# Masked mean of gathered item embeddings, projected to item logits with bias

A Trainium2 kernel in raw Bass, and a series of changes to it. Each change is traced through the code, then its result is given.

For each tile of 128 users, DVE turns the ids into keys, extracts the 40 largest in rounds of eight, and Pool gathers the first 36 rows in nine chunks of four into four `rows` buffers that ACT has zeroed. DVE adds the chunks, folds them into `total`, runs a branch for users with more than 36 valid ids, and scales by the reciprocal count. PE transposes each mean, ACT and DVE split means and weights into high and low float32r parts, and PE multiplies them over 61 staggered blocks of 500 items into six PSUM banks. DVE adds the bias, which PE spreads over partitions and ACT copies out, and SP loads weights and stores results. Ordering between engines comes from explicit semaphores, and within an engine from these and its queue order.

## The reference

~~~python
import numpy as np
import jax
import jax.numpy as jnp
def _softmax(x, axis=-1):
    return jax.nn.softmax(x, axis=axis)
def _gelu(x):
    return jax.nn.gelu(x, approximate=True)
def _silu(x):
    return jax.nn.silu(x)
def _sigmoid(x):
    return jax.nn.sigmoid(x)
def _layernorm(x, axis=-1, eps=1e-05):
    m = jnp.mean(x, axis=axis, keepdims=True)
    v = jnp.var(x, axis=axis, keepdims=True)
    return (x - m) / jnp.sqrt(v + eps)
def _scatter_add(tgt, idx, src, axis=0):
    return tgt.at[idx].add(src)
def _segment_sum(src, seg, n):
    return jax.ops.segment_sum(src, seg, n)
kernel_name = 'mk_rec_standalone_d1_rec_r8_a6f00c'
def setup_inputs(seed: int=0):
    np.random.seed(seed)
    _w = jnp.asarray
    def _rec_inputs():
        import jax
        import jax.numpy as jnp
        _rk = jax.random.key(seed)
        r_sequence_ids = jax.random.randint(jax.random.fold_in(_rk, 1), (1024, 200), 35, 109962, jnp.int32)
        return r_sequence_ids
    r_sequence_ids = _rec_inputs()
    def _L0_rec_setup():
        import jax, jax.numpy as jnp
        import numpy as np
        N_ITEMS = 12500
        HIDDEN = 512
        BATCH = 64
        SEQ = 200
        key = jax.random.key(seed)
        k1, k2, k3 = jax.random.split(key, 3)
        sequence_ids = jax.random.randint(k1, (BATCH, SEQ), 0, 13750, dtype=jnp.int64 if jax.config.jax_enable_x64 else jnp.int32)
        emb_table = jax.random.normal(k2, (N_ITEMS, HIDDEN), dtype=jnp.float32) * 0.02
        proj_w = jax.random.normal(k3, (HIDDEN, N_ITEMS), dtype=jnp.float32) * 0.02
        proj_b = jnp.zeros((N_ITEMS,), dtype=jnp.float32)
        return {'sequence_ids': sequence_ids, 'emb_table': emb_table, 'proj_w': proj_w, 'proj_b': proj_b}
    _L0_rec_all = _L0_rec_setup()
    _L0_rec_in = {k: v for k, v in _L0_rec_all.items() if k in ('emb_table', 'proj_w', 'proj_b')}
    del _L0_rec_all
    return {'r_sequence_ids': r_sequence_ids, 'L0_rec_emb_table': _L0_rec_in['emb_table'], 'L0_rec_proj_w': _L0_rec_in['proj_w'], 'L0_rec_proj_b': _L0_rec_in['proj_b']}
def reference(r_sequence_ids, L0_rec_emb_table, L0_rec_proj_w, L0_rec_proj_b):
    import jax
    import jax.numpy as jnp
    def _L0_rec_ref(sequence_ids, emb_table, proj_w, proj_b):
        import jax, jax.numpy as jnp
        import numpy as np
        N_ITEMS = 12500
        HIDDEN = 512
        BATCH = 64
        SEQ = 200
        valid = sequence_ids < emb_table.shape[0]
        safe_ids = jnp.where(valid, sequence_ids, 0)
        seq_emb = emb_table[safe_ids]
        seq_emb = seq_emb * valid[..., None].astype(seq_emb.dtype)
        denom = jnp.maximum(valid.sum(axis=1, keepdims=True).astype(seq_emb.dtype), 1.0)
        user_repr = seq_emb.sum(axis=1) / denom
        logits = user_repr @ proj_w + proj_b
        return logits
    y = _L0_rec_ref(r_sequence_ids, L0_rec_emb_table, L0_rec_proj_w, L0_rec_proj_b)
    return y
_drawn_inputs = setup_inputs
def setup_inputs(seed=0):
    import zlib
    import numpy as np
    out = dict(_drawn_inputs(seed))
    spreads = {'L0_rec_proj_b': (0.0, 0.1)}
    factors = {'L0_rec_emb_table': 2.918, 'L0_rec_proj_w': 2.914}
    for name, (base, spread) in spreads.items():
        noise = np.random.default_rng([zlib.crc32(name.encode()), seed]).standard_normal(out[name].shape)
        drawn = base * np.exp(spread * noise) if base else spread * noise
        out[name] = jnp.asarray(drawn.astype(out[name].dtype))
    for name, factor in factors.items():
        out[name] = (out[name] * factor).astype(out[name].dtype)
    return out
~~~

## The kernel

This version passes the check below.

~~~python
import concourse.bass as bass
from concourse import mybir
from contextlib import ExitStack
def mean_embedding_projection(nc, ids, table, proj, bias, out, FAST=36,
                              JOIN=(0, 6, 11, 16, 21, 26, 31, 36)):
    F32, F32R, BF16 = mybir.dt.float32, mybir.dt.float32r, mybir.dt.bfloat16
    I32, U32 = mybir.dt.int32, mybir.dt.uint32
    ALU, ACT, AX = mybir.AluOpType, mybir.ActivationFunctionType, mybir.AxisListType
    P = 128
    USERS, SEQ = ids.shape
    ITEMS, HID = table.shape
    TILES = USERS // P
    K = HID // P
    TOP = 8
    BW = 500
    NB = ITEMS // BW
    CH = 4
    BACK = 2
    TURNS = TOP // BACK
    LISTED = -(-FAST // TOP) * TOP
    PARTS = FAST // CH
    CHUNKS = PARTS * TILES
    BLOCKS = JOIN[-1] + NB
    RAW, SPLIT, BIAS, STAGE, ROWS, LISTS = 2, 4, 3, 2, 4, 2
    POOL_TILES = 4
    BANKS = 6
    LEAD_W = 5
    LEAD_BIAS = 2
    PART_AT = (0, 32, 64)
    BIAS_ROWS = PART_AT[-1] + NB
    LEAD_LOW = SPLIT - 1
    MORE = -(-(SEQ - FAST) // TOP)
    AGAIN = LISTED - FAST
    KEY_OPS = 4
    SORT_OPS = KEY_OPS + 2 * (LISTED // TOP)
    assert NB <= PART_AT[1] and BIAS_ROWS <= P
    assert CH == 4 and PARTS >= 3 and NB * BW == ITEMS and PARTS * CH == FAST and TOP % CH == 0 and PARTS * POOL_TILES % ROWS == 0
    assert len(JOIN) == TILES and JOIN[0] == 0 and TILES % POOL_TILES == 0 and POOL_TILES % LISTS == 0
    def tiles(q):
        here = [t for t in range(TILES) if JOIN[t] <= q < JOIN[t] + NB]
        return here[0], len(here)
    def after_block(q):
        return sum(tiles(x)[1] for x in range(q + 1))
    most_tiles = max(tiles(q)[1] for q in range(BLOCKS))
    def due(q):
        def step(c):
            t, j = divmod(c, PARTS)
            return max(0, JOIN[t - 1] - 2 - (j + 1) * (JOIN[t - 1] - JOIN[t]) // PARTS)
        return [c for c in range(PARTS, CHUNKS) if step(c) == q]
    assert sorted(sum(map(due, range(BLOCKS)), [])) == list(range(PARTS, CHUNKS))
    def gathered(c):
        return CH * (c // ROWS + 1)
    w_view = proj.rearrange("(k p) n -> p k n", p=P)
    out_view = out.rearrange("(m p) n -> p m n", p=P)
    ids_view = ids.rearrange("(m p) s -> p m s", p=P)
    bias_view = bias.rearrange("(b n) -> b n", n=BW)
    ctx = ExitStack()
    with ctx:
        def sb(name, shape, dt):
            return ctx.enter_context(nc.sbuf_tensor(name, shape, dt))
        def sem(name):
            return ctx.enter_context(nc.semaphore(name))
        ids_sb = sb("ids_sb", [P, TILES, SEQ], I32)
        shift = sb("shift", [P, SEQ], F32)
        key = sb("key", [P, SEQ], F32)
        top = sb("top", [P, LISTED], F32)
        index = sb("index", [P, LISTS, LISTED], U32)
        count = sb("count", [P, TILES], F32)
        count1 = sb("count1", [P, TILES], F32)
        inv_count = sb("inv_count", [P, TILES], F32)
        limit = sb("limit", [P, MORE], I32)
        over = sb("over", [P, TILES, MORE], F32)
        ones = sb("ones", [P, 1], F32)
        zero = sb("zero", [P, 1], F32)
        hit = sb("hit", [1, TILES, MORE], F32)
        rounds_f = sb("rounds_f", [1, 2 * TILES], F32)
        need = sb("need", [1, 2 * TILES], I32)
        rows = sb("rows", [P, ROWS, CH, HID], F32)
        sums = sb("sums", [P, CH, HID], F32)
        total = sb("total", [P, HID], F32)
        mean = sb("mean", [P, HID], F32)
        ident = sb("ident", [P, P], F32)
        mean_hi = sb("mean_hi", [P, TILES, K * P], F32R)
        mean_lo = sb("mean_lo", [P, TILES, K * P], F32R)
        fb_key = sb("fb_key", [P, SEQ + AGAIN], F32)
        fb_top = sb("fb_top", [P, TOP], F32)
        fb_index = sb("fb_index", [P, TOP], U32)
        fb_rows = sb("fb_rows", [P, BACK + 1, HID], F32)
        w_raw = sb("w_raw", [P, RAW, K, BW], F32)
        w_hi = sb("w_hi", [P, SPLIT, K, BW], F32R)
        w_lo = sb("w_lo", [P, SPLIT, K, BW], F32R)
        bias_raw = sb("bias_raw", [BIAS_ROWS, BW], F32)
        bias_parts = sb("bias_parts", [BIAS_ROWS, BW], BF16)
        pick = sb("pick", [BIAS_ROWS, NB], BF16)
        bias_sb = sb("bias_sb", [P, BIAS, BW], F32)
        stage = sb("stage", [P, STAGE, most_tiles, BW], F32)
        valid = stage[:, 0].rearrange("p m n -> p (m n)")[:, 0:TILES * SEQ].rearrange("p (t s) -> p t s", t=TILES)
        acc = ctx.enter_context(nc.psum_tensor("acc", [P, BANKS, 512], F32))
        turned = ctx.enter_context(nc.psum_tensor("turned", [P, K * P], F32))
        overs = turned[0:1]
        spread = ctx.enter_context(nc.psum_tensor("spread", [P, 512], F32))
        s_ids0 = sem("first_ids_loaded")
        s_ids = sem("ids_loaded")
        s_const = sem("constants_set")
        s_ident = sem("identity_built")
        s_sort = sem("sort_steps")
        s_index = sem("index_ready")
        s_count = sem("count_steps")
        s_overs = sem("overs_summed")
        s_need = sem("needs_ready")
        s_zeroed = sem("chunks_zeroed")
        s_rows = [sem(f"rows_gathered{i}") for i in range(ROWS)]
        s_summed = sem("chunks_summed")
        s_folded = sem("sums_folded")
        s_mean = sem("means_ready")
        s_turned = sem("means_turned")
        s_mean_hi = sem("mean_hi_ready")
        s_mean_lo = sem("mean_lo_ready")
        s_fb = [sem(f"branch_steps{t}") for t in range(TILES)]
        s_fb_go = sem("branch_index_ready")
        s_fb_rows = sem("branch_rows_gathered")
        s_pool_passed = sem("pool_passed")
        s_dve_passed = sem("dve_passed")
        s_raw = [sem(f"w_loaded{i}") for i in range(RAW)]
        s_bias_zero = sem("bias_rows_zeroed")
        s_bias_raw = sem("bias_loaded")
        s_bias_hi = sem("bias_high_ready")
        s_bias_parts = sem("bias_split_steps")
        s_pick = sem("pick_steps")
        s_spread = sem("bias_spread")
        s_bias = sem("bias_ready")
        s_w_hi = sem("w_hi_ready")
        s_w_lo = sem("w_lo_ready")
        s_product = sem("products_done")
        s_moved = sem("banks_freed")
        s_stored = [sem(f"stored{i}") for i in range(STAGE)]
        block = ctx.enter_context(nc.Block())
        def further(engine, t):
            return (engine.value_load(need[0:1, bass.ds(t + TILES, 1)], min_val=0, max_val=MORE),
                    engine.value_load(need[0:1, bass.ds(t, 1)], min_val=0, max_val=MORE * TILES))
        @block.sync
        def _(sp):
            def load_w(q):
                if q >= RAW:
                    sp.wait_ge(s_w_lo, q - RAW + 1)
                sp.dma_start(w_raw[:, q % RAW], w_view[:, :, bass.ts(q % NB, BW)]).then_inc(s_raw[q % RAW], 16)
            sp.dma_start(ids_sb[:, 0], ids_view[:, 0]).then_inc(s_ids0, 16)
            sp.dma_start(ids_sb[:, 1:], ids_view[:, 1:]).then_inc(s_ids, 16)
            sp.wait_ge(s_bias_zero, 1)
            for at in PART_AT:
                sp.dma_start(bias_raw[at:at + NB], bias_view).then_inc(s_bias_raw, 16)
            for q in range(LEAD_W):
                load_w(q)
            for q in range(BLOCKS):
                if q + LEAD_W < BLOCKS:
                    load_w(q + LEAD_W)
                first, n = tiles(q)
                sp.wait_ge(s_moved, BANKS + after_block(q))
                sp.dma_start(out_view[:, first:first + n, bass.ts(q % NB, BW)],
                             stage[:, q % STAGE, 0:n]).then_inc(s_stored[q % STAGE], 16)
            for i in range(STAGE):
                sp.wait_ge(s_stored[i], 16 * len(range(i, BLOCKS, STAGE)))
        @block.gpsimd
        def _(pool):
            def alone():
                pool.sem_inc(s_pool_passed, 1)
            pool.memset(ident[:], 0.0).then_inc(s_ident, 1)
            pool.wait_ge(s_ident, 1)
            pool.affine_select(out=ident[:], in_=ident[:], compare_op=ALU.not_equal, fill=1.0, base=0,
                               pattern=[[-1, P]], channel_multiplier=1).then_inc(s_ident, 1)
            pool.iota(limit[:], pattern=[[TOP, MORE]], base=FAST, channel_multiplier=0).then_inc(s_ident, 1)
            def gather(dst, column):
                return pool.indirect_dma_start(
                    out=dst, out_offset=None, in_=table,
                    in_offset=bass.IndirectOffsetOnAxis(ap=column, axis=0),
                    bounds_check=ITEMS - 1, oob_is_err=False)
            with pool.Fori(0, TILES // POOL_TILES) as i:
                for tt in range(POOL_TILES):
                    t = POOL_TILES * i + tt
                    for j in range(PARTS):
                        buf = (PARTS * tt + j) % ROWS
                        if CH * j % TOP == 0:
                            pool.wait_ge(s_index, LISTED // TOP * t + (CH * j // TOP + 1))
                        pool.wait_ge(s_zeroed, PARTS * t + (j + 1))
                        alone()
                        for c in range(CH):
                            gather(rows[:, buf, c, :], index[:, tt % LISTS, CH * j + c:CH * j + c + 1]).then_inc(
                                s_rows[buf], 16)
                    pool.wait_ge(s_need, 1)
                    rounds, rounds_before = further(pool, t)
                    with pool.If(rounds > 0):
                        with pool.Fori(0, rounds) as r:
                            for turn in range(TURNS):
                                pool.wait_ge(s_fb_go, TURNS * (rounds_before + r) + (turn + 1))
                                alone()
                                for c in range(BACK):
                                    gather(fb_rows[:, c, :], fb_index[:, BACK * turn + c:BACK * turn + c + 1]).then_inc(
                                        s_fb_rows, 16)
        @block.scalar
        def _(act):
            def clear(c):
                if c >= ROWS:
                    act.wait_ge(s_summed, c - ROWS + 1)
                nc.scalar.activation(rows[:, c % ROWS].rearrange("p c d -> p (c d)"),
                                     zero[:, 0:1].to_broadcast([P, CH * HID]), ACT.Copy).then_inc(s_zeroed, 1)
            def w_high(q):
                if q >= SPLIT:
                    act.wait_ge(s_product, after_block(q - SPLIT))
                act.wait_ge(s_raw[q % RAW], 16 * (q // RAW + 1))
                nc.scalar.activation(w_hi[:, q % SPLIT], w_raw[:, q % RAW], ACT.Copy).then_inc(s_w_hi, 1)
            def mean_high(t):
                act.wait_ge(s_turned, t + 1)
                nc.scalar.activation(mean_hi[:, t], turned[:], ACT.Copy).then_inc(s_mean_hi, 1)
            def bias_copy(q):
                act.wait_ge(s_spread, q + 1)
                if q >= BIAS:
                    act.wait_ge(s_moved, BANKS + after_block(q - BIAS))
                nc.scalar.activation(bias_sb[:, q % BIAS], spread[:, 0:BW], ACT.Copy).then_inc(s_bias, 1)
            act.wait_ge(s_const, 1)
            for c in range(ROWS):
                clear(c)
            act.wait_ge(s_bias_raw, 16 * len(PART_AT))
            nc.scalar.activation(bias_parts[:], bias_raw[:], ACT.Copy).then_inc(s_bias_hi, 1)
            for q in range(RAW):
                w_high(q)
            for c in range(PARTS):
                clear(c + ROWS)
                if RAW <= c + 1 < SPLIT:
                    w_high(c + 1)
                if c < LEAD_BIAS:
                    bias_copy(c)
            mean_high(0)
            for q in range(BLOCKS):
                if q + LEAD_BIAS < BLOCKS:
                    bias_copy(q + LEAD_BIAS)
                for c in due(q):
                    if c + ROWS < CHUNKS:
                        clear(c + ROWS)
                if q + SPLIT < BLOCKS:
                    w_high(q + SPLIT)
                if q + 2 in JOIN:
                    mean_high(JOIN.index(q + 2))
        @block.vector
        def _(dve):
            def alone():
                dve.sem_inc(s_dve_passed, 1)
            def keys(dst, t, step, at):
                dve.tensor_scalar(shift[:], ids_sb[:, t], 0.0, float(ITEMS), ALU.is_lt, ALU.mult).then_inc(step, 1)
                dve.wait_ge(step, at + 1)
                dve.tensor_tensor(dst, shift[:], ids_sb[:, t], ALU.add).then_inc(step, 1)
                dve.wait_ge(step, at + 2)
                dve.tensor_scalar(dst, dst, 0.0, -1.0, ALU.max, ALU.mult).then_inc(step, 1)
                dve.wait_ge(step, at + 3)
                dve.tensor_scalar(dst, dst, float(ITEMS), 0.0, ALU.add, ALU.max).then_inc(step, 1)
                dve.wait_ge(step, at + 4)
            def sort(t):
                at = SORT_OPS * t
                keys(key[:], t, s_sort, at)
                for r in range(LISTED // TOP):
                    eight = top[:, TOP * r:TOP * (r + 1)]
                    dve.max(eight, key[:]).then_inc(s_sort, 1)
                    dve.wait_ge(s_sort, at + KEY_OPS + 2 * r + 1)
                    dve.tensor_scalar(index[:, t % LISTS, TOP * r:TOP * (r + 1)], eight, -1.0, float(ITEMS),
                                      ALU.mult, ALU.add).then_inc(s_index, 1)
                    dve.match_replace(key[:], eight, key[:], -1.0).then_inc(s_sort, 1)
                    dve.wait_ge(s_sort, at + KEY_OPS + 2 * r + 2)
            def add_chunk(c):
                t, j = divmod(c, PARTS)
                if j == 0:
                    return
                if j == 1:
                    dve.wait_ge(s_rows[(c - 1) % ROWS], 16 * gathered(c - 1))
                else:
                    dve.wait_ge(s_summed, c)
                dve.wait_ge(s_rows[c % ROWS], 16 * gathered(c))
                dve.tensor_tensor(sums[:], rows[:, (c - 1) % ROWS] if j == 1 else sums[:], rows[:, c % ROWS],
                                  ALU.add).then_inc(s_summed, 2 if j == 1 else 1)
                if j == PARTS - 1:
                    half = CH // 2
                    dve.wait_ge(s_summed, c + 1)
                    dve.tensor_tensor(sums[:, 0:half], sums[:, 0:half], sums[:, half:], ALU.add).then_inc(s_folded, 1)
                    dve.wait_ge(s_folded, 2 * t + 1)
                    dve.tensor_tensor(total[:], sums[:, 0], sums[:, 1], ALU.add).then_inc(s_folded, 1)
            def mean_of(t):
                dve.wait_ge(s_folded, 2 * (t + 1))
                rounds, rounds_before = further(dve, t)
                with dve.If(rounds > 0):
                    keys(fb_key[:, 0:SEQ], t, s_fb[t], 0)
                    at = KEY_OPS
                    for r in range(LISTED // TOP):
                        dve.max(fb_top[:], fb_key[:, 0:SEQ]).then_inc(s_fb[t], 1)
                        dve.wait_ge(s_fb[t], at + 2 * r + 1)
                        dve.match_replace(fb_key[:, 0:SEQ], fb_top[:], fb_key[:, 0:SEQ], -1.0).then_inc(s_fb[t], 1)
                        dve.wait_ge(s_fb[t], at + 2 * r + 2)
                    at += 2 * (LISTED // TOP) + 1
                    dve.tensor_copy(fb_key[:, SEQ:], fb_top[:, TOP - AGAIN:]).then_inc(s_fb[t], 1)
                    dve.wait_ge(s_fb[t], at)
                    per_round = 2 * TURNS + 2
                    with dve.Fori(0, rounds) as r:
                        step = per_round * r + at
                        dve.max(fb_top[:], fb_key[:]).then_inc(s_fb[t], 1)
                        dve.wait_ge(s_fb[t], step + 1)
                        alone()
                        dve.match_replace(fb_key[:], fb_top[:], fb_key[:], -1.0).then_inc(s_fb[t], 1)
                        dve.tensor_scalar(fb_index[:], fb_top[:], -1.0, float(ITEMS), ALU.mult, ALU.add)
                        for turn in range(TURNS):
                            dve.memset(fb_rows[:, 0:BACK, :], 0.0).then_inc(s_fb_go, 1)
                            done = TURNS * (rounds_before + r) + (turn + 1)
                            dve.wait_ge(s_fb_rows, 16 * BACK * done)
                            dve.tensor_reduce(fb_rows[:, BACK, :],
                                              fb_rows[:, 0:BACK, :].rearrange("p c d -> p d c"),
                                              AX.X, ALU.add).then_inc(s_fb[t], 1)
                            dve.wait_ge(s_fb[t], step + (2 + 2 * turn + 1))
                            dve.tensor_tensor(total[:], total[:], fb_rows[:, BACK, :], ALU.add).then_inc(s_fb[t], 1)
                            dve.wait_ge(s_fb[t], step + (2 + 2 * turn + 2))
                            alone()
                dve.tensor_scalar(mean[:], total[:], inv_count[:, t:t + 1], None, ALU.mult).then_inc(s_mean, 1)
            def mean_low(t):
                dve.wait_ge(s_mean_hi, t + 1)
                dve.tensor_tensor(mean_lo[:, t], turned[:], mean_hi[:, t].bitcast(F32), ALU.subtract).then_inc(
                    s_mean_lo, 1)
            def w_low(q):
                dve.wait_ge(s_w_hi, q + 1)
                dve.tensor_tensor(w_lo[:, q % SPLIT], w_raw[:, q % RAW], w_hi[:, q % SPLIT].bitcast(F32),
                                  ALU.subtract).then_inc(s_w_lo, 1)
            def move_out(q):
                first, n = tiles(q)
                dve.wait_ge(s_bias, q + 1)
                if q >= STAGE:
                    dve.wait_ge(s_stored[q % STAGE], 16 * (q // STAGE))
                for r in range(after_block(q) - n, after_block(q)):
                    m = r - (after_block(q) - n)
                    dve.wait_ge(s_product, r + 1)
                    dve.tensor_tensor(stage[:, q % STAGE, m], acc[:, r % BANKS, 0:BW],
                                      bias_sb[:, q % BIAS], ALU.add).then_inc(s_moved, 1)
            dve.memset(zero[:], 0.0).then_inc(s_const, 1)
            dve.memset(bias_raw[:], 0.0).then_inc(s_bias_zero, 1)
            dve.memset(ones[:], 1.0).then_inc(s_moved, BANKS)
            dve.wait_ge(s_ids0, 16)
            sort(0)
            dve.wait_ge(s_ident, 2)
            low, lowest = (slice(at, at + NB) for at in PART_AT[1:])
            dve.tensor_tensor(pick[:], ident[0:BIAS_ROWS, 0:NB], ident[0:BIAS_ROWS, low], ALU.add).then_inc(s_pick, 1)
            dve.wait_ge(s_pick, 1)
            dve.tensor_tensor(pick[:], pick[:], ident[0:BIAS_ROWS, lowest], ALU.add).then_inc(s_pick, 1)
            dve.wait_ge(s_bias_hi, 1)
            dve.tensor_tensor(bias_parts[low], bias_raw[low], bias_parts[low], ALU.subtract)
            dve.tensor_tensor(bias_raw[lowest], bias_raw[lowest], bias_parts[lowest], ALU.subtract).then_inc(s_bias_parts, 1)
            dve.wait_ge(s_bias_parts, 1)
            dve.tensor_copy(bias_parts[lowest], bias_raw[lowest]).then_inc(s_bias_parts, 1)
            dve.wait_ge(s_bias_parts, 2)
            dve.tensor_tensor(bias_parts[lowest], bias_raw[lowest], bias_parts[lowest], ALU.subtract).then_inc(
                s_bias_parts, 1)
            dve.wait_ge(s_ids, 16)
            sort(1)
            dve.tensor_scalar(valid, ids_sb[:], float(ITEMS), None, ALU.is_lt).then_inc(s_count, 1)
            dve.wait_ge(s_count, 1)
            dve.tensor_reduce(count[:], valid, AX.X, ALU.add).then_inc(s_count, 1)
            dve.wait_ge(s_count, 2)
            dve.wait_ge(s_ident, 3)
            dve.tensor_tensor(over[:], count[:].rearrange("p (t o) -> p t o", o=1).to_broadcast([P, TILES, MORE]),
                              limit[:].rearrange("p (o r) -> p o r", o=1).to_broadcast([P, TILES, MORE]),
                              ALU.is_gt).then_inc(s_count, 1)
            dve.tensor_scalar(count1[:], count[:], 1.0, None, ALU.max).then_inc(s_count, 1)
            dve.wait_ge(s_count, 4)
            dve.reciprocal(inv_count[:], count1[:]).then_inc(s_count, 1)
            add_chunk(0)
            w_low(0)
            dve.wait_ge(s_count, 5)
            dve.wait_ge(s_overs, 1)
            dve.tensor_scalar(hit[:].rearrange("o t r -> o (t r)"), overs[0:1, 0:TILES * MORE], 1.0, None,
                              ALU.min).then_inc(s_count, 1)
            dve.wait_ge(s_count, 6)
            dve.memset(rounds_f[:, 0:1], 0.0)
            for t in range(1, TILES):
                dve.tensor_reduce(rounds_f[:, t:t + 1], hit[:, 0:t].rearrange("o t r -> o (t r)"), AX.X, ALU.add)
            dve.tensor_reduce(rounds_f[:, TILES:], hit[:], AX.X, ALU.add).then_inc(s_count, 1)
            dve.wait_ge(s_count, 7)
            dve.tensor_copy(need[:], rounds_f[:]).then_inc(s_need, 1)
            dve.wait_ge(s_need, 1)
            for c in range(1, PARTS):
                add_chunk(c)
                if c < LEAD_LOW:
                    w_low(c)
            mean_of(0)
            mean_low(0)
            for q in range(BLOCKS):
                for c in due(q):
                    add_chunk(c)
                    if c % PARTS == 0 and c // PARTS + 1 < TILES:
                        sort(c // PARTS + 1)
                if q + 2 in JOIN:
                    mean_of(JOIN.index(q + 2))
                if q + LEAD_LOW < BLOCKS:
                    w_low(q + LEAD_LOW)
                move_out(q)
                if q + 2 in JOIN:
                    mean_low(JOIN.index(q + 2))
        @block.tensor
        def _(pe):
            def turn(t):
                pe.wait_ge(s_mean, t + 1)
                if t:
                    pe.wait_ge(s_mean_lo, t)
                for k in range(K):
                    last = nc.tensor.transpose(turned[:, k * P:(k + 1) * P], mean[:, k * P:(k + 1) * P], ident[:])
                last.then_inc(s_turned, 1)
            def spread_bias(q, j):
                if q:
                    pe.wait_ge(s_bias, j + q)
                block = (j + q) % NB
                nc.tensor.matmul(spread[:, 0:BW], pick[:, bass.ds(block, 1)].to_broadcast([BIAS_ROWS, P]), bias_parts[:],
                                 start=True, stop=True).then_inc(s_spread, 1)
            def products(q, j):
                first, n = tiles(q)
                if q + LEAD_BIAS < BLOCKS:
                    spread_bias(q + LEAD_BIAS, j)
                pe.wait_ge(s_w_lo, j + (q + 1))
                buf = (j + q) % SPLIT
                for m in range(n):
                    r = j * n + (after_block(q) - n + m)
                    pe.wait_ge(s_moved, r + 1)
                    bank = acc[:, bass.ds(r % BANKS, 1), 0:BW].rearrange("p o n -> p (o n)")
                    for k in range(K):
                        hi, lo = (x[:, first + m, k * P:(k + 1) * P] for x in (mean_hi, mean_lo))
                        high, low = (x[:, bass.ds(buf, 1), k].rearrange("p o n -> p (o n)") for x in (w_hi, w_lo))
                        nc.tensor.matmul(bank, hi, high, start=k == 0, stop=False)
                        nc.tensor.matmul(bank, hi, low, start=False, stop=False)
                        last = nc.tensor.matmul(bank, lo, high, start=False, stop=k == K - 1)
                    last.then_inc(s_product, 1)
            pe.wait_ge(s_count, 3)
            pe.wait_ge(s_moved, BANKS)
            nc.tensor.matmul(overs[0:1, 0:TILES * MORE], ones[:], over[:].rearrange("p t r -> p (t r)"),
                             start=True, stop=True).then_inc(s_overs, 1)
            pe.wait_ge(s_pick, 2)
            pe.wait_ge(s_bias_parts, 3)
            for q in range(LEAD_BIAS):
                spread_bias(q, 0)
            pe.wait_ge(s_ident, 2)
            turn(0)
            q = 0
            while q < BLOCKS:
                first, n = tiles(q)
                pe.wait_ge(s_mean_lo, first + n)
                if q + 1 in JOIN:
                    turn(JOIN.index(q + 1))
                run = 1
                while q + run < BLOCKS and tiles(q + run) == (first, n) and q + run + 1 not in JOIN \
                        and q + run != BLOCKS - LEAD_BIAS:
                    run += 1
                if run > 1:
                    with pe.Fori(0, run) as j:
                        products(q, j)
                else:
                    products(q, 0)
                q += run
_INS = ["r_sequence_ids", "L0_rec_emb_table", "L0_rec_proj_w", "L0_rec_proj_b"]
def kernel(**inputs):
    import numpy as _np
    import concourse.bacc as _bacc
    from concourse import mybir as _mybir
    from concourse.bass_utils import run_bass_kernel_spmd as _run
    nc = _bacc.Bacc("TRN2", target_bir_lowering=False, num_devices=1)
    arrays, args = {}, []
    for name in _INS:
        a = _np.ascontiguousarray(inputs[name])
        arrays[f"in_{name}_dram"] = a
        args.append(nc.dram_tensor(f"in_{name}_dram", a.shape, _mybir.dt.from_np(a.dtype), kind="ExternalInput").ap())
    shape = (arrays["in_r_sequence_ids_dram"].shape[0], arrays["in_L0_rec_proj_w_dram"].shape[1])
    args.append(nc.dram_tensor("out_0_dram", shape, _mybir.dt.float32, kind="ExternalOutput").ap())
    mean_embedding_projection(nc, *args)
    r = _run(nc, [arrays], core_ids=[0])
    return r.results[0]["out_0_dram"]
~~~

## The check

Each version is built for the chip and then run in the instruction-level simulator with its race detector on. The run must end, and the outputs must be finite and agree with the reference within bounds. A version can fail by a data race (a PSUM bank conflict among them), a semaphore race, a deadlock, NaN or inf, wrong values, a read of memory that it has not written, or a refusal by the build. The simulator fills memory that was never written with NaN and refuses most reads of bytes that still belong to an earlier tile.

## Change 1, to the kernel above

~~~diff
--- before.py
+++ after.py
@@ -29,6 +29,7 @@
     PART_AT = (0, 32, 64)
     BIAS_ROWS = PART_AT[-1] + NB
     LEAD_LOW = SPLIT - 1
+    HIGH_AFTER, LOW_AFTER, BIAS_AFTER = (5, 7), (4, 6), (2, 3)
     MORE = -(-(SEQ - FAST) // TOP)
     AGAIN = LISTED - FAST
     KEY_OPS = 4
@@ -225,10 +226,10 @@
                 w_high(q)
             for c in range(PARTS):
                 clear(c + ROWS)
-                if RAW <= c + 1 < SPLIT:
-                    w_high(c + 1)
-                if c < LEAD_BIAS:
-                    bias_copy(c)
+                if c in BIAS_AFTER:
+                    bias_copy(BIAS_AFTER.index(c))
+                if c in HIGH_AFTER:
+                    w_high(RAW + HIGH_AFTER.index(c))
             mean_high(0)
             for q in range(BLOCKS):
                 if q + LEAD_BIAS < BLOCKS:
@@ -338,6 +339,18 @@
             dve.memset(ones[:], 1.0).then_inc(s_moved, BANKS)
             dve.wait_ge(s_ids0, 16)
             sort(0)
+            dve.wait_ge(s_ids, 16)
+            dve.tensor_scalar(valid, ids_sb[:], float(ITEMS), None, ALU.is_lt).then_inc(s_count, 1)
+            dve.wait_ge(s_count, 1)
+            dve.tensor_reduce(count[:], valid, AX.X, ALU.add).then_inc(s_count, 1)
+            dve.wait_ge(s_count, 2)
+            dve.wait_ge(s_ident, 3)
+            dve.tensor_tensor(over[:], count[:].rearrange("p (t o) -> p t o", o=1).to_broadcast([P, TILES, MORE]),
+                              limit[:].rearrange("p (o r) -> p o r", o=1).to_broadcast([P, TILES, MORE]),
+                              ALU.is_gt).then_inc(s_count, 1)
+            dve.tensor_scalar(count1[:], count[:], 1.0, None, ALU.max).then_inc(s_count, 1)
+            dve.wait_ge(s_count, 4)
+            dve.reciprocal(inv_count[:], count1[:]).then_inc(s_count, 1)
             dve.wait_ge(s_ident, 2)
             low, lowest = (slice(at, at + NB) for at in PART_AT[1:])
             dve.tensor_tensor(pick[:], ident[0:BIAS_ROWS, 0:NB], ident[0:BIAS_ROWS, low], ALU.add).then_inc(s_pick, 1)
@@ -351,39 +364,42 @@
             dve.wait_ge(s_bias_parts, 2)
             dve.tensor_tensor(bias_parts[lowest], bias_raw[lowest], bias_parts[lowest], ALU.subtract).then_inc(
                 s_bias_parts, 1)
-            dve.wait_ge(s_ids, 16)
-            sort(1)
-            dve.tensor_scalar(valid, ids_sb[:], float(ITEMS), None, ALU.is_lt).then_inc(s_count, 1)
-            dve.wait_ge(s_count, 1)
-            dve.tensor_reduce(count[:], valid, AX.X, ALU.add).then_inc(s_count, 1)
-            dve.wait_ge(s_count, 2)
-            dve.wait_ge(s_ident, 3)
-            dve.tensor_tensor(over[:], count[:].rearrange("p (t o) -> p t o", o=1).to_broadcast([P, TILES, MORE]),
-                              limit[:].rearrange("p (o r) -> p o r", o=1).to_broadcast([P, TILES, MORE]),
-                              ALU.is_gt).then_inc(s_count, 1)
-            dve.tensor_scalar(count1[:], count[:], 1.0, None, ALU.max).then_inc(s_count, 1)
-            dve.wait_ge(s_count, 4)
-            dve.reciprocal(inv_count[:], count1[:]).then_inc(s_count, 1)
-            add_chunk(0)
-            w_low(0)
-            dve.wait_ge(s_count, 5)
-            dve.wait_ge(s_overs, 1)
-            dve.tensor_scalar(hit[:].rearrange("o t r -> o (t r)"), overs[0:1, 0:TILES * MORE], 1.0, None,
-                              ALU.min).then_inc(s_count, 1)
-            dve.wait_ge(s_count, 6)
-            dve.memset(rounds_f[:, 0:1], 0.0)
-            for t in range(1, TILES):
-                dve.tensor_reduce(rounds_f[:, t:t + 1], hit[:, 0:t].rearrange("o t r -> o (t r)"), AX.X, ALU.add)
-            dve.tensor_reduce(rounds_f[:, TILES:], hit[:], AX.X, ALU.add).then_inc(s_count, 1)
-            dve.wait_ge(s_count, 7)
-            dve.tensor_copy(need[:], rounds_f[:]).then_inc(s_need, 1)
-            dve.wait_ge(s_need, 1)
-            for c in range(1, PARTS):
+            for c in range(PARTS):
                 add_chunk(c)
-                if c < LEAD_LOW:
-                    w_low(c)
+                if c == 1:
+                    dve.wait_ge(s_ids, 16)
+                    dve.tensor_scalar(valid, ids_sb[:], float(ITEMS), None, ALU.is_lt).then_inc(s_count, 1)
+                    dve.wait_ge(s_count, 1)
+                    dve.tensor_reduce(count[:], valid, AX.X, ALU.add).then_inc(s_count, 1)
+                    dve.wait_ge(s_count, 2)
+                    dve.wait_ge(s_ident, 3)
+                    dve.tensor_tensor(over[:], count[:].rearrange("p (t o) -> p t o", o=1).to_broadcast([P, TILES, MORE]),
+                                      limit[:].rearrange("p (o r) -> p o r", o=1).to_broadcast([P, TILES, MORE]),
+                                      ALU.is_gt).then_inc(s_count, 1)
+                    dve.tensor_scalar(count1[:], count[:], 1.0, None, ALU.max).then_inc(s_count, 1)
+                    dve.wait_ge(s_count, 4)
+                    dve.reciprocal(inv_count[:], count1[:]).then_inc(s_count, 1)
+                if c == 2:
+                    sort(1)
+                if c == 3:
+                    dve.wait_ge(s_count, 5)
+                    dve.wait_ge(s_overs, 1)
+                    dve.tensor_scalar(hit[:].rearrange("o t r -> o (t r)"), overs[0:1, 0:TILES * MORE], 1.0, None,
+                                      ALU.min).then_inc(s_count, 1)
+                    dve.wait_ge(s_count, 6)
+                    dve.memset(rounds_f[:, 0:1], 0.0)
+                    for t in range(1, TILES):
+                        dve.tensor_reduce(rounds_f[:, t:t + 1], hit[:, 0:t].rearrange("o t r -> o (t r)"), AX.X, ALU.add)
+                    dve.tensor_reduce(rounds_f[:, TILES:], hit[:], AX.X, ALU.add).then_inc(s_count, 1)
+                    dve.wait_ge(s_count, 7)
+                    dve.tensor_copy(need[:], rounds_f[:]).then_inc(s_need, 1)
+                    dve.wait_ge(s_need, 1)
+                if c in LOW_AFTER:
+                    w_low(LOW_AFTER.index(c))
             mean_of(0)
             mean_low(0)
+            for q in range(len(LOW_AFTER), LEAD_LOW):
+                w_low(q)
             for q in range(BLOCKS):
                 for c in due(q):
                     add_chunk(c)
~~~

The count steps, `sort(1)` and the round counts move into tile 0's chunk loop, and the lead `w_high`, `bias_copy` and `w_low` calls are re-timed, the last `w_low` following `mean_low(0)`. Two things are to be checked: whether ACT's `bias_copy` and `clear` waits are met without a cycle through PE's `s_count` wait, and whether `w_low` covers every block once in order.

PE's `pe.wait_ge(s_count, 3)` is met by the count steps after `sort(0)`, which wait, besides their own `s_count` steps, only for SP's `s_ids` and Pool's `s_ident`. ACT's `bias_copy(0)` follows `clear(6)`, which waits for `s_summed` 3 from `add_chunk(2)`; DVE reaches that before its `s_overs` wait. No circle forms. `w_low` runs for 0 and 1 in the chunk loop, 2 after `mean_low(0)`, and 3 to 60 in the block loop: each block once.

The count steps, however, now stand twice: after `sort(0)` and again under `if c == 1:`. The first copy has passed `dve.wait_ge(s_count, 4)` before the second begins. The second rewrites `valid`, a view of `stage`, and its `dve.wait_ge(s_count, 1)` is already true, so nothing holds `dve.tensor_reduce(count[:], valid, ...)` for that write.

The Trainium skill's page "VectorE: DVE Perf Modes" says the drain between Vector ops does not make such a read safe. The rewritten bytes are equal, so a chip is unharmed here, but the later waits for 6 and 7 are stale too. The race on `stage` comes first.

Verdict: it fails with a data race.

Result: the version failed with a data race.

~~~text
RaceCondition: Single-core race (core 0)
READ(stage) without proper synchronization with prior op WRITE(stage) which is DVE instruction #35, but this READ is only synchronized with DVE instructions through #32.
Prior Instruction I-1897 : DVE TensorScalarPtr wait:S[ids_loaded]>=16 out=[dt.float32@stage_set:[[5000, 128], [1, 1600]]] in=[dt.int32@ids_sb_set:[[1600, 128], [1, 1600]], 12500] op0=AluOpType.is_lt reverse0=False op1=AluOpType.bypass reverse1=False apply_transpose=False is_tensor_scalar_addr=False is_scalar_tensor_tensor=False is_tensor_tensor_scan=False negate_second_output=False  update:S[count_steps]++1
[cut]
~~~

## Change 2, to the kernel above

~~~diff
--- before.py
+++ after.py
@@ -29,6 +29,7 @@
     PART_AT = (0, 32, 64)
     BIAS_ROWS = PART_AT[-1] + NB
     LEAD_LOW = SPLIT - 1
+    HIGH_AFTER, LOW_AFTER, BIAS_AFTER = (5, 7), (4, 6), (2, 3)
     MORE = -(-(SEQ - FAST) // TOP)
     AGAIN = LISTED - FAST
     KEY_OPS = 4
@@ -225,10 +226,10 @@
                 w_high(q)
             for c in range(PARTS):
                 clear(c + ROWS)
-                if RAW <= c + 1 < SPLIT:
-                    w_high(c + 1)
-                if c < LEAD_BIAS:
-                    bias_copy(c)
+                if c in BIAS_AFTER:
+                    bias_copy(BIAS_AFTER.index(c))
+                if c in HIGH_AFTER:
+                    w_high(RAW + HIGH_AFTER.index(c))
             mean_high(0)
             for q in range(BLOCKS):
                 if q + LEAD_BIAS < BLOCKS:
@@ -338,6 +339,18 @@
             dve.memset(ones[:], 1.0).then_inc(s_moved, BANKS)
             dve.wait_ge(s_ids0, 16)
             sort(0)
+            dve.wait_ge(s_ids, 16)
+            dve.tensor_scalar(valid, ids_sb[:], float(ITEMS), None, ALU.is_lt).then_inc(s_count, 1)
+            dve.wait_ge(s_count, 1)
+            dve.tensor_reduce(count[:], valid, AX.X, ALU.add).then_inc(s_count, 1)
+            dve.wait_ge(s_count, 2)
+            dve.wait_ge(s_ident, 3)
+            dve.tensor_tensor(over[:], count[:].rearrange("p (t o) -> p t o", o=1).to_broadcast([P, TILES, MORE]),
+                              limit[:].rearrange("p (o r) -> p o r", o=1).to_broadcast([P, TILES, MORE]),
+                              ALU.is_gt).then_inc(s_count, 1)
+            dve.tensor_scalar(count1[:], count[:], 1.0, None, ALU.max).then_inc(s_count, 1)
+            dve.wait_ge(s_count, 4)
+            dve.reciprocal(inv_count[:], count1[:]).then_inc(s_count, 1)
             dve.wait_ge(s_ident, 2)
             low, lowest = (slice(at, at + NB) for at in PART_AT[1:])
             dve.tensor_tensor(pick[:], ident[0:BIAS_ROWS, 0:NB], ident[0:BIAS_ROWS, low], ALU.add).then_inc(s_pick, 1)
@@ -351,39 +364,29 @@
             dve.wait_ge(s_bias_parts, 2)
             dve.tensor_tensor(bias_parts[lowest], bias_raw[lowest], bias_parts[lowest], ALU.subtract).then_inc(
                 s_bias_parts, 1)
-            dve.wait_ge(s_ids, 16)
-            sort(1)
-            dve.tensor_scalar(valid, ids_sb[:], float(ITEMS), None, ALU.is_lt).then_inc(s_count, 1)
-            dve.wait_ge(s_count, 1)
-            dve.tensor_reduce(count[:], valid, AX.X, ALU.add).then_inc(s_count, 1)
-            dve.wait_ge(s_count, 2)
-            dve.wait_ge(s_ident, 3)
-            dve.tensor_tensor(over[:], count[:].rearrange("p (t o) -> p t o", o=1).to_broadcast([P, TILES, MORE]),
-                              limit[:].rearrange("p (o r) -> p o r", o=1).to_broadcast([P, TILES, MORE]),
-                              ALU.is_gt).then_inc(s_count, 1)
-            dve.tensor_scalar(count1[:], count[:], 1.0, None, ALU.max).then_inc(s_count, 1)
-            dve.wait_ge(s_count, 4)
-            dve.reciprocal(inv_count[:], count1[:]).then_inc(s_count, 1)
-            add_chunk(0)
-            w_low(0)
-            dve.wait_ge(s_count, 5)
-            dve.wait_ge(s_overs, 1)
-            dve.tensor_scalar(hit[:].rearrange("o t r -> o (t r)"), overs[0:1, 0:TILES * MORE], 1.0, None,
-                              ALU.min).then_inc(s_count, 1)
-            dve.wait_ge(s_count, 6)
-            dve.memset(rounds_f[:, 0:1], 0.0)
-            for t in range(1, TILES):
-                dve.tensor_reduce(rounds_f[:, t:t + 1], hit[:, 0:t].rearrange("o t r -> o (t r)"), AX.X, ALU.add)
-            dve.tensor_reduce(rounds_f[:, TILES:], hit[:], AX.X, ALU.add).then_inc(s_count, 1)
-            dve.wait_ge(s_count, 7)
-            dve.tensor_copy(need[:], rounds_f[:]).then_inc(s_need, 1)
-            dve.wait_ge(s_need, 1)
-            for c in range(1, PARTS):
+            for c in range(PARTS):
                 add_chunk(c)
-                if c < LEAD_LOW:
-                    w_low(c)
+                if c == 2:
+                    sort(1)
+                if c == 3:
+                    dve.wait_ge(s_count, 5)
+                    dve.wait_ge(s_overs, 1)
+                    dve.tensor_scalar(hit[:].rearrange("o t r -> o (t r)"), overs[0:1, 0:TILES * MORE], 1.0, None,
+                                      ALU.min).then_inc(s_count, 1)
+                    dve.wait_ge(s_count, 6)
+                    dve.memset(rounds_f[:, 0:1], 0.0)
+                    for t in range(1, TILES):
+                        dve.tensor_reduce(rounds_f[:, t:t + 1], hit[:, 0:t].rearrange("o t r -> o (t r)"), AX.X, ALU.add)
+                    dve.tensor_reduce(rounds_f[:, TILES:], hit[:], AX.X, ALU.add).then_inc(s_count, 1)
+                    dve.wait_ge(s_count, 7)
+                    dve.tensor_copy(need[:], rounds_f[:]).then_inc(s_need, 1)
+                    dve.wait_ge(s_need, 1)
+                if c in LOW_AFTER:
+                    w_low(LOW_AFTER.index(c))
             mean_of(0)
             mean_low(0)
+            for q in range(len(LOW_AFTER), LEAD_LOW):
+                w_low(q)
             for q in range(BLOCKS):
                 for c in due(q):
                     add_chunk(c)
~~~

The count steps move ahead of the bias split, `sort(1)` and the round counts move into tile 0's chunk loop, and the lead `w_high`, `bias_copy` and `w_low` calls are re-timed. Two things are to be checked: whether `w_low` reaches every block once in order, and whether the `w_high`, `load_w` and `w_low` waits on `s_raw`, `s_w_hi` and `s_w_lo` form no cycle with `s_summed`.

The chunk loop calls `w_low(0)` after chunk 4 and `w_low(1)` after chunk 6. `range(len(LOW_AFTER), LEAD_LOW)` is `range(2, 3)`, which gives `w_low(2)` after `mean_low(0)`, and the block loop gives 3 to 60. All 61 blocks are covered once, in order, so a count of `s_w_lo` names the block it stands for.

ACT runs `w_high(0)` and `w_high(1)` before its chunk loop. `w_high(2)` stands behind `clear(9)`, which waits for `s_summed` 6, and needs `load_w(2)`, which waits for `s_w_lo` 1. DVE supplies both: `w_low(0)` after `add_chunk(4)` needs only `s_w_hi` 1, and `add_chunk(5)` raises `s_summed` to 6 using a buffer cleared at ACT's `c` = 1.

`w_high(3)` stands behind `clear(11)`, `s_summed` 8, and needs `load_w(3)`, `s_w_lo` 2. `w_low(1)` after `add_chunk(6)` and then `add_chunk(7)` supply them. DVE first needs `w_high(2)` and `w_high(3)` in `mean_low(0)`, whose `mean_high(0)` is queued behind them on ACT, after every chunk of tile 0. No wait points back, so no cycle forms.

Verdict: it passes the check.

Result: the version passed the check.

## Change 3, on top of change 2

~~~diff
--- before.py
+++ after.py
@@ -20,6 +20,7 @@
     LISTED = -(-FAST // TOP) * TOP
     PARTS = FAST // CH
     CHUNKS = PARTS * TILES
+    SORT_AT = (2, 3, 4, 5, 6)
     BLOCKS = JOIN[-1] + NB
     RAW, SPLIT, BIAS, STAGE, ROWS, LISTS = 2, 4, 3, 2, 4, 2
     POOL_TILES = 4
@@ -35,7 +36,7 @@
     KEY_OPS = 4
     SORT_OPS = KEY_OPS + 2 * (LISTED // TOP)
     assert NB <= PART_AT[1] and BIAS_ROWS <= P
-    assert CH == 4 and PARTS >= 3 and NB * BW == ITEMS and PARTS * CH == FAST and TOP % CH == 0 and PARTS * POOL_TILES % ROWS == 0
+    assert len(SORT_AT) == LISTED // TOP and CH == 4 and PARTS >= 3 and NB * BW == ITEMS and PARTS * CH == FAST and TOP % CH == 0 and PARTS * POOL_TILES % ROWS == 0
     assert len(JOIN) == TILES and JOIN[0] == 0 and TILES % POOL_TILES == 0 and POOL_TILES % LISTS == 0
     def tiles(q):
         here = [t for t in range(TILES) if JOIN[t] <= q < JOIN[t] + NB]
@@ -254,10 +255,11 @@
                 dve.wait_ge(step, at + 3)
                 dve.tensor_scalar(dst, dst, float(ITEMS), 0.0, ALU.add, ALU.max).then_inc(step, 1)
                 dve.wait_ge(step, at + 4)
-            def sort(t):
+            def sort(t, rounds=range(LISTED // TOP)):
                 at = SORT_OPS * t
-                keys(key[:], t, s_sort, at)
-                for r in range(LISTED // TOP):
+                if 0 in rounds:
+                    keys(key[:], t, s_sort, at)
+                for r in rounds:
                     eight = top[:, TOP * r:TOP * (r + 1)]
                     dve.max(eight, key[:]).then_inc(s_sort, 1)
                     dve.wait_ge(s_sort, at + KEY_OPS + 2 * r + 1)
@@ -390,8 +392,8 @@
             for q in range(BLOCKS):
                 for c in due(q):
                     add_chunk(c)
-                    if c % PARTS == 0 and c // PARTS + 1 < TILES:
-                        sort(c // PARTS + 1)
+                    if c // PARTS + 1 < TILES:
+                        sort(c // PARTS + 1, [r for r in range(LISTED // TOP) if c % PARTS == SORT_AT[r]])
                 if q + 2 in JOIN:
                     mean_of(JOIN.index(q + 2))
                 if q + LEAD_LOW < BLOCKS:
~~~

In the block loop, `sort` for the next tile is split into single rounds placed after the chunks that `SORT_AT` names, instead of running whole after a tile's first chunk. Two things are to be checked: whether `key` and the absolute `s_sort` counts carry correctly from one round to the next, and whether every `s_index` step Pool waits for precedes the `add_chunk` that needs its gathers.

`SORT_AT` places rounds 0 to 4 after chunks 2, 3, 4, 5 and 6 of a tile, and `if 0 in rounds:` builds `key` once, before round 0. Only `sort` writes `key`; the branch in `mean_of` works on `fb_key`. Each round raises `s_sort` by 2 and waits for `at + KEY_OPS + 2 * r + 2` before it returns, so the next round finds `match_replace` finished. Four key steps and five rounds make 14, which is `SORT_OPS`, so the next tile's `at` starts exactly where this one ended.

Pool's wait for tile `t` runs from `5 * t + 1` at chunk 0 to `5 * t + 5` at chunk 8. `sort(0)` and `sort(1)` still run whole before the block loop. From tile 2 on, all five rounds of `sort(t)` follow chunks 2 to 6 of tile `t - 1`, ahead of every `add_chunk` of tile `t` in DVE's order. No add waits for a gather whose list is still to come.

The rounds write `index` slot `t % LISTS`, last used by tile `t - 2`. DVE waited on `s_rows` for all nine of that tile's chunks before round 0, so those gathers are complete.

Verdict: it passes the check.

Result: the version passed the check.

## Change 4, on top of change 2

~~~diff
--- before.py
+++ after.py
@@ -43,12 +43,15 @@
     def after_block(q):
         return sum(tiles(x)[1] for x in range(q + 1))
     most_tiles = max(tiles(q)[1] for q in range(BLOCKS))
-    def due(q):
-        def step(c):
+    def before(q):
+        return after_block(q - 1) if q > 0 else q
+    def due(q, m):
+        def at(c):
             t, j = divmod(c, PARTS)
-            return max(0, JOIN[t - 1] - 2 - (j + 1) * (JOIN[t - 1] - JOIN[t]) // PARTS)
-        return [c for c in range(PARTS, CHUNKS) if step(c) == q]
-    assert sorted(sum(map(due, range(BLOCKS)), [])) == list(range(PARTS, CHUNKS))
+            first, last = before(JOIN[t - 1] - 2), before(JOIN[t] - 2)
+            return max(0, first - (j + 1) * (first - last) // PARTS)
+        return [c for c in range(PARTS, CHUNKS) if at(c) == before(q) + m]
+    assert sorted(c for q in range(BLOCKS) for m in range(tiles(q)[1]) for c in due(q, m)) == list(range(PARTS, CHUNKS))
     def gathered(c):
         return CH * (c // ROWS + 1)
     w_view = proj.rearrange("(k p) n -> p k n", p=P)
@@ -204,6 +207,10 @@
                     act.wait_ge(s_summed, c - ROWS + 1)
                 nc.scalar.activation(rows[:, c % ROWS].rearrange("p c d -> p (c d)"),
                                      zero[:, 0:1].to_broadcast([P, CH * HID]), ACT.Copy).then_inc(s_zeroed, 1)
+            def clear_behind(c):
+                for x in {0: [], 1: [c - 1, c]}.get(c % PARTS, [c]):
+                    if x + ROWS < CHUNKS:
+                        clear(x + ROWS)
             def w_high(q):
                 if q >= SPLIT:
                     act.wait_ge(s_product, after_block(q - SPLIT))
@@ -225,7 +232,7 @@
             for q in range(RAW):
                 w_high(q)
             for c in range(PARTS):
-                clear(c + ROWS)
+                clear_behind(c)
                 if c in BIAS_AFTER:
                     bias_copy(BIAS_AFTER.index(c))
                 if c in HIGH_AFTER:
@@ -234,9 +241,10 @@
             for q in range(BLOCKS):
                 if q + LEAD_BIAS < BLOCKS:
                     bias_copy(q + LEAD_BIAS)
-                for c in due(q):
-                    if c + ROWS < CHUNKS:
-                        clear(c + ROWS)
+                for m in range(tiles(q)[1]):
+                    for c in due(q, m):
+                        if c + ROWS < CHUNKS:
+                            clear(c + ROWS)
                 if q + SPLIT < BLOCKS:
                     w_high(q + SPLIT)
                 if q + 2 in JOIN:
@@ -282,6 +290,11 @@
                     dve.tensor_tensor(sums[:, 0:half], sums[:, 0:half], sums[:, half:], ALU.add).then_inc(s_folded, 1)
                     dve.wait_ge(s_folded, 2 * t + 1)
                     dve.tensor_tensor(total[:], sums[:, 0], sums[:, 1], ALU.add).then_inc(s_folded, 1)
+            def add_due(q, m):
+                for c in due(q, m):
+                    add_chunk(c)
+                    if c % PARTS == 0 and c // PARTS + 1 < TILES:
+                        sort(c // PARTS + 1)
             def mean_of(t):
                 dve.wait_ge(s_folded, 2 * (t + 1))
                 rounds, rounds_before = further(dve, t)
@@ -331,6 +344,8 @@
                     dve.wait_ge(s_stored[q % STAGE], 16 * (q // STAGE))
                 for r in range(after_block(q) - n, after_block(q)):
                     m = r - (after_block(q) - n)
+                    if m:
+                        add_due(q, m)
                     dve.wait_ge(s_product, r + 1)
                     dve.tensor_tensor(stage[:, q % STAGE, m], acc[:, r % BANKS, 0:BW],
                                       bias_sb[:, q % BIAS], ALU.add).then_inc(s_moved, 1)
@@ -388,10 +403,7 @@
             for q in range(len(LOW_AFTER), LEAD_LOW):
                 w_low(q)
             for q in range(BLOCKS):
-                for c in due(q):
-                    add_chunk(c)
-                    if c % PARTS == 0 and c // PARTS + 1 < TILES:
-                        sort(c // PARTS + 1)
+                add_due(q, 0)
                 if q + 2 in JOIN:
                     mean_of(JOIN.index(q + 2))
                 if q + LEAD_LOW < BLOCKS:
~~~

Chunk adds are scheduled by output tile rather than block, some inside `move_out`, and `clear_behind` replaces `clear` in ACT's prologue, while its block loop keeps `clear(c + ROWS)`. Two things are to be checked: whether each tile's chunks are all added before its `mean_of`, and whether every `s_summed` count that ACT's `clear` awaits is reachable by DVE without a `w_high` queued behind that `clear`.

A tile's last chunk, `j` = 8, has `at(c)` equal to `before(JOIN[t] - 2)`. That is position `m` = 0 of block `JOIN[t] - 2`, where `add_due(q, 0)` runs ahead of `mean_of`. Every tile is complete before its mean.

For tile 4, `first` is `before(14)` = 25 and `last` is `before(19)` = 43, so chunk `j` lies at 25 + 2(`j` + 1). Chunk 36 lies at 27, block 14 with `m` = 2; chunk 37 lies at 29, block 15 with `m` = 1. `add_chunk(36)` returns at once, and `add_chunk(37)` adds 2 to `s_summed`. Chunk 35 brings the count to 36 at the start of block 14, and nothing else in that block raises it.

ACT in block 14 issues `clear(40)`, which waits for 37; `w_high(18)` and `mean_high(3)` are queued behind it. DVE in block 14 ends with `mean_low(3)`, which waits for `s_mean_hi` 4 from `mean_high(3)`. `add_chunk(37)` comes only after that, in `move_out(15)`. ACT waits for DVE's 37 and DVE for ACT's fourth mean. Block 15 holds a second circle, `w_low(18)` on `w_high(18)`, but `mean_low(3)` is reached first.

Verdict: it deadlocks.

Result: the version deadlocked.

~~~text
DeadlockException: Deadlock detected!
simulate(): machine quiescent with 8 timeline(s) still parked — deadlock:
  Core 0: ACT waits for DVE, DVE waits for ACT.
  The program has branches, so an instruction said to be still to come may never run.
  Core 0: ACT is stuck at I-1499 (Activation, kernel.py:208): chunks_summed (Sem114) is 36 and must be >= 37. DVE I-2858 (TensorTensor, kernel.py:285) would add 2, but comes 5 instructions after I-2849, where DVE is stuck; 31 more instructions would add to it.
  Core 0: DVE is stuck at I-2849 (TensorTensor, kernel.py:334): mean_hi_ready (Sem118) is 3 and must be >= 4. ACT I-1504 (Activation, kernel.py:221) would add 1, but comes 3 instructions after I-1499, where ACT is stuck; 4 more instructions would add to it.
[cut]
~~~

## Change 5, on top of change 2

~~~diff
--- before.py
+++ after.py
@@ -43,12 +43,15 @@
     def after_block(q):
         return sum(tiles(x)[1] for x in range(q + 1))
     most_tiles = max(tiles(q)[1] for q in range(BLOCKS))
-    def due(q):
-        def step(c):
+    def before(q):
+        return after_block(q - 1) if q > 0 else q
+    def due(q, m):
+        def at(c):
             t, j = divmod(c, PARTS)
-            return max(0, JOIN[t - 1] - 2 - (j + 1) * (JOIN[t - 1] - JOIN[t]) // PARTS)
-        return [c for c in range(PARTS, CHUNKS) if step(c) == q]
-    assert sorted(sum(map(due, range(BLOCKS)), [])) == list(range(PARTS, CHUNKS))
+            first, last = before(JOIN[t - 1] - 2), before(JOIN[t] - 2)
+            return max(0, first - (j + 1) * (first - last) // PARTS)
+        return [c for c in range(PARTS, CHUNKS) if at(c) == before(q) + m]
+    assert sorted(c for q in range(BLOCKS) for m in range(tiles(q)[1]) for c in due(q, m)) == list(range(PARTS, CHUNKS))
     def gathered(c):
         return CH * (c // ROWS + 1)
     w_view = proj.rearrange("(k p) n -> p k n", p=P)
@@ -204,6 +207,10 @@
                     act.wait_ge(s_summed, c - ROWS + 1)
                 nc.scalar.activation(rows[:, c % ROWS].rearrange("p c d -> p (c d)"),
                                      zero[:, 0:1].to_broadcast([P, CH * HID]), ACT.Copy).then_inc(s_zeroed, 1)
+            def clear_behind(c):
+                for x in {0: [], 1: [c - 1, c]}.get(c % PARTS, [c]):
+                    if x + ROWS < CHUNKS:
+                        clear(x + ROWS)
             def w_high(q):
                 if q >= SPLIT:
                     act.wait_ge(s_product, after_block(q - SPLIT))
@@ -225,7 +232,7 @@
             for q in range(RAW):
                 w_high(q)
             for c in range(PARTS):
-                clear(c + ROWS)
+                clear_behind(c)
                 if c in BIAS_AFTER:
                     bias_copy(BIAS_AFTER.index(c))
                 if c in HIGH_AFTER:
@@ -234,9 +241,9 @@
             for q in range(BLOCKS):
                 if q + LEAD_BIAS < BLOCKS:
                     bias_copy(q + LEAD_BIAS)
-                for c in due(q):
-                    if c + ROWS < CHUNKS:
-                        clear(c + ROWS)
+                for m in range(tiles(q)[1]):
+                    for c in due(q, m):
+                        clear_behind(c)
                 if q + SPLIT < BLOCKS:
                     w_high(q + SPLIT)
                 if q + 2 in JOIN:
@@ -282,6 +289,11 @@
                     dve.tensor_tensor(sums[:, 0:half], sums[:, 0:half], sums[:, half:], ALU.add).then_inc(s_folded, 1)
                     dve.wait_ge(s_folded, 2 * t + 1)
                     dve.tensor_tensor(total[:], sums[:, 0], sums[:, 1], ALU.add).then_inc(s_folded, 1)
+            def add_due(q, m):
+                for c in due(q, m):
+                    add_chunk(c)
+                    if c % PARTS == 0 and c // PARTS + 1 < TILES:
+                        sort(c // PARTS + 1)
             def mean_of(t):
                 dve.wait_ge(s_folded, 2 * (t + 1))
                 rounds, rounds_before = further(dve, t)
@@ -331,6 +343,8 @@
                     dve.wait_ge(s_stored[q % STAGE], 16 * (q // STAGE))
                 for r in range(after_block(q) - n, after_block(q)):
                     m = r - (after_block(q) - n)
+                    if m:
+                        add_due(q, m)
                     dve.wait_ge(s_product, r + 1)
                     dve.tensor_tensor(stage[:, q % STAGE, m], acc[:, r % BANKS, 0:BW],
                                       bias_sb[:, q % BIAS], ALU.add).then_inc(s_moved, 1)
@@ -388,10 +402,7 @@
             for q in range(len(LOW_AFTER), LEAD_LOW):
                 w_low(q)
             for q in range(BLOCKS):
-                for c in due(q):
-                    add_chunk(c)
-                    if c % PARTS == 0 and c // PARTS + 1 < TILES:
-                        sort(c // PARTS + 1)
+                add_due(q, 0)
                 if q + 2 in JOIN:
                     mean_of(JOIN.index(q + 2))
                 if q + LEAD_LOW < BLOCKS:
~~~

Chunk adds are scheduled by output tile rather than block, some inside `move_out`, and ACT clears through `clear_behind`, which defers a tile's first clear to its second chunk. Two things are to be checked: whether ACT's `s_summed` waits and DVE's `s_w_hi` waits in `w_low` form no cycle across blocks, and whether `clear_behind` clears each chunk's `rows` buffer once, in order, before its gather.

In block `q` ACT's clears follow only chunks due in block `q`, and a first chunk now asks for nothing. The rest wait for at most `c + 1`, which `add_chunk(c)` itself supplies. DVE reaches that add past `w_low(q + 3)`, whose `w_high(q + 3)` stands in ACT's block `q - 1`. Inside `move_out` it also waits for `products(q)`, whose latest need from ACT is `bias_copy(q + 1)`, in block `q - 1` too. `mean_low` needs `mean_high` from ACT's block `q`, behind its clears, but DVE finishes every add of block `q` first. For tile 4, chunk 36 lies in block 14 and chunk 37 in block 15; `clear(40)` and `clear(41)` both stand in block 15 and are released when `add_chunk(37)` lifts `s_summed` from 36 to 38.

`clear_behind` yields nothing for `j` = 0, two clears in order for `j` = 1, and one otherwise, with none past clear 71. Clears 0 to 3 start, chunks 0 to 8 give 4 to 12, and the block loop gives 13 to 71: each buffer use once, ascending. The Trainium skill's page "PSUM — Partial Sum Buffer" states that ScalarE's queue is strict FIFO, so Pool's `s_zeroed` of `c + 1` marks chunk `c` cleared before its gather.

Verdict: it passes the check.

Result: the version passed the check.
